# Deeper lag between the two expert products and a larger hidden-chunk ring in the fused MoE and low-rank kernel

A Trainium2 kernel in raw Bass, reviewed for correctness before it was run.

## The reference

~~~python
import numpy as np
import jax
import jax.numpy as jnp
def _softmax(x, axis=-1):
    return jax.nn.softmax(x, axis=axis)
def _gelu(x):
    return jax.nn.gelu(x, approximate=True)
def _silu(x):
    return jax.nn.silu(x)
def _sigmoid(x):
    return jax.nn.sigmoid(x)
def _layernorm(x, axis=-1, eps=1e-05):
    m = jnp.mean(x, axis=axis, keepdims=True)
    v = jnp.var(x, axis=axis, keepdims=True)
    return (x - m) / jnp.sqrt(v + eps)
def _scatter_add(tgt, idx, src, axis=0):
    return tgt.at[idx].add(src)
def _segment_sum(src, seg, n):
    return jax.ops.segment_sum(src, seg, n)
kernel_name = 'mk_cond_resid_d2_seqx_r8_6b4e1d'
def setup_inputs(seed: int=0):
    np.random.seed(seed)
    _w = jnp.asarray
    def _rec_inputs():
        import jax
        import jax.numpy as jnp
        _rk = jax.random.key(seed)
        x = -0.0001538 + 1 * jax.random.normal(jax.random.fold_in(_rk, 1), (8, 128, 128), jnp.float32)
        _lenS = 128 - jax.random.randint(jax.random.fold_in(_rk, 7), (8,), 0, max(1, 128 // 4) + 1, jnp.int32)
        _lenS2 = 128 - jax.random.randint(jax.random.fold_in(_rk, 8), (8,), 0, max(1, 128 // 4) + 1, jnp.int32)
        cond_1024 = 0.00782532 + 1.00527 * jax.random.normal(jax.random.fold_in(_rk, 11), (8, 128), jnp.float32)
        return (x, cond_1024)
    x, cond_1024 = _rec_inputs()
    def _L0_cond_setup():
        import jax, jax.numpy as jnp
        import numpy as np
        NUM_EXPERTS = 4
        TOP_K = 2
        key = jax.random.key(seed)
        ks = jax.random.split(key, 16)
        B, L, D, E, H = (8, 96, 128, NUM_EXPERTS, 512)
        s = 0.02
        return {'context_c': jax.random.normal(ks[0], (B, L, D), jnp.float32), 'time_cond': jax.random.normal(ks[1], (B, D), jnp.float32), 'gate_w': jax.random.normal(ks[2], (3 * D, E), jnp.float32) * s, 'gate_b': jnp.zeros((E,), jnp.float32), 'time_w': jax.random.normal(ks[3], (D, 2 * E), jnp.float32) * s, 'time_b': jnp.zeros((2 * E,), jnp.float32), 'ew1': jax.random.normal(ks[4], (E, D, H), jnp.float32) * s, 'eb1': jnp.zeros((E, H), jnp.float32), 'ew2': jax.random.normal(ks[5], (E, H, D), jnp.float32) * s, 'eb2': jnp.zeros((E, D), jnp.float32), 'sw1': jax.random.normal(ks[6], (D, H), jnp.float32) * s, 'sb1': jnp.zeros((H,), jnp.float32), 'sw2': jax.random.normal(ks[7], (H, D), jnp.float32) * s, 'sb2': jnp.zeros((D,), jnp.float32)}
    _L0_cond_all = _L0_cond_setup()
    _L0_cond_in = {k: v for k, v in _L0_cond_all.items() if k in ('gate_w', 'gate_b', 'time_w', 'time_b', 'ew1', 'eb1', 'ew2', 'eb2', 'sw1', 'sb1', 'sw2', 'sb2')}
    del _L0_cond_all
    def _L1_cond_setup():
        import jax, jax.numpy as jnp
        import numpy as np
        RANK = 8
        LN_EPS = 1e-05
        key = jax.random.key(seed)
        ks = jax.random.split(key, 8)
        B, T, D = (16, 128, 128)
        A = 128
        I = 128
        OUT = D * RANK * 4
        s = 0.02
        return {'x': jax.random.normal(ks[0], (B, T, D), jnp.float32), 'ada_emb': jax.random.normal(ks[1], (B, A), jnp.float32), 'base_up': jax.random.normal(ks[2], (D, D), jnp.float32) * s, 'base_down': jax.random.normal(ks[3], (D, D), jnp.float32) * s, 'ln_gamma': jnp.ones((A,), jnp.float32), 'ln_beta': jnp.zeros((A,), jnp.float32), 'W1': jax.random.normal(ks[4], (A, I), jnp.float32) / np.sqrt(A), 'bias1': jnp.zeros((I,), jnp.float32), 'W2': jax.random.normal(ks[5], (I, OUT), jnp.float32) / np.sqrt(I), 'bias2': jnp.zeros((OUT,), jnp.float32)}
    _L1_cond_all = _L1_cond_setup()
    _L1_cond_in = {k: v for k, v in _L1_cond_all.items() if k in ('base_up', 'base_down', 'ln_gamma', 'ln_beta', 'W1', 'bias1', 'W2', 'bias2')}
    del _L1_cond_all
    return {'x': x, 'cond_1024': cond_1024, 'L0_cond_gate_w': _L0_cond_in['gate_w'], 'L0_cond_gate_b': _L0_cond_in['gate_b'], 'L0_cond_time_w': _L0_cond_in['time_w'], 'L0_cond_time_b': _L0_cond_in['time_b'], 'L0_cond_ew1': _L0_cond_in['ew1'], 'L0_cond_eb1': _L0_cond_in['eb1'], 'L0_cond_ew2': _L0_cond_in['ew2'], 'L0_cond_eb2': _L0_cond_in['eb2'], 'L0_cond_sw1': _L0_cond_in['sw1'], 'L0_cond_sb1': _L0_cond_in['sb1'], 'L0_cond_sw2': _L0_cond_in['sw2'], 'L0_cond_sb2': _L0_cond_in['sb2'], 'L1_cond_base_up': _L1_cond_in['base_up'], 'L1_cond_base_down': _L1_cond_in['base_down'], 'L1_cond_ln_gamma': _L1_cond_in['ln_gamma'], 'L1_cond_ln_beta': _L1_cond_in['ln_beta'], 'L1_cond_W1': _L1_cond_in['W1'], 'L1_cond_bias1': _L1_cond_in['bias1'], 'L1_cond_W2': _L1_cond_in['W2'], 'L1_cond_bias2': _L1_cond_in['bias2']}
def reference(x, cond_1024, L0_cond_gate_w, L0_cond_gate_b, L0_cond_time_w, L0_cond_time_b, L0_cond_ew1, L0_cond_eb1, L0_cond_ew2, L0_cond_eb2, L0_cond_sw1, L0_cond_sb1, L0_cond_sw2, L0_cond_sb2, L1_cond_base_up, L1_cond_base_down, L1_cond_ln_gamma, L1_cond_ln_beta, L1_cond_W1, L1_cond_bias1, L1_cond_W2, L1_cond_bias2):
    import jax
    import jax.numpy as jnp
    def _L0_cond_ref(context_c, time_cond, gate_w, gate_b, time_w, time_b, ew1, eb1, ew2, eb2, sw1, sb1, sw2, sb2):
        import jax, jax.numpy as jnp
        import numpy as np
        NUM_EXPERTS = 4
        TOP_K = 2
        B, L, D = context_c.shape
        E, K = (NUM_EXPERTS, TOP_K)
        L_head = L_wrist = L // 3
        head = context_c[:, :L_head]
        wrist = context_c[:, L_head:L_head + L_wrist]
        proprio = context_c[:, L_head + L_wrist:]
        full_agg = context_c.mean(axis=1)
        hp_agg = jnp.concatenate([head, proprio], axis=1).mean(axis=1)
        wp_agg = jnp.concatenate([wrist, proprio], axis=1).mean(axis=1)
        gate_in = jnp.concatenate([full_agg, hp_agg, wp_agg], axis=-1)
        gate_logits = gate_in @ gate_w + gate_b
        mod = jax.nn.silu(time_cond) @ time_w + time_b
        scale, shift = jnp.split(mod, 2, axis=-1)
        gate_logits = gate_logits * (1.0 + scale) + shift
        gate_scores = jax.nn.softmax(gate_logits, axis=-1)
        topk_w, topk_i = jax.lax.top_k(gate_scores, K)
        topk_w = topk_w / (topk_w.sum(axis=-1, keepdims=True) + 1e-08)
        onehot = (topk_i[..., None] == jnp.arange(E)[None, None, :]).astype(context_c.dtype)
        w_be = jnp.sum(topk_w[..., None] * onehot, axis=1)
        mask = np.ones((E, L), dtype=np.float32)
        mask[1, L_head:L_head + L_wrist] = 0.0
        mask[2, :L_head] = 0.0
        mask = jnp.asarray(mask)
        out = jnp.zeros_like(context_c)
        for e in range(E):
            h = jax.nn.gelu(context_c @ ew1[e] + eb1[e], approximate=True)
            y = h @ ew2[e] + eb2[e]
            out = out + w_be[:, e][:, None, None] * mask[e][None, :, None] * y
        shared = jax.nn.gelu(context_c @ sw1 + sb1, approximate=True) @ sw2 + sb2
        return out + shared
    def _L1_cond_ref(x, ada_emb, base_up, base_down, ln_gamma, ln_beta, W1, bias1, W2, bias2):
        import jax, jax.numpy as jnp
        import numpy as np
        RANK = 8
        LN_EPS = 1e-05
        B, T, D = x.shape
        R = RANK
        mu = jnp.mean(ada_emb, axis=-1, keepdims=True)
        var = jnp.mean(jnp.square(ada_emb - mu), axis=-1, keepdims=True)
        c = (ada_emb - mu) / jnp.sqrt(var + LN_EPS) * ln_gamma + ln_beta
        h = jax.nn.gelu(c @ W1 + bias1, approximate=False)
        w = h @ W2 + bias2
        a1, b1, a2, b2 = [t.reshape(B, D, R) for t in jnp.split(w, 4, axis=-1)]
        u = jnp.einsum('btd,bdr->btr', x, a2)
        mid = jnp.einsum('btd,dl->btl', x, base_down) + jnp.einsum('btr,blr->btl', u, b2)
        mid = jax.nn.gelu(mid, approximate=False)
        v = jnp.einsum('blr,btl->btr', b1, mid)
        out = jnp.einsum('btl,kl->btk', mid, base_up) + jnp.einsum('bkr,btr->btk', a1, v)
        return x + out
    x = x + _L0_cond_ref(x, cond_1024, L0_cond_gate_w, L0_cond_gate_b, L0_cond_time_w, L0_cond_time_b, L0_cond_ew1, L0_cond_eb1, L0_cond_ew2, L0_cond_eb2, L0_cond_sw1, L0_cond_sb1, L0_cond_sw2, L0_cond_sb2)
    x = x + _L1_cond_ref(x, cond_1024, L1_cond_base_up, L1_cond_base_down, L1_cond_ln_gamma, L1_cond_ln_beta, L1_cond_W1, L1_cond_bias1, L1_cond_W2, L1_cond_bias2)
    return x
_drawn_inputs = setup_inputs
def setup_inputs(seed=0):
    import zlib
    import numpy as np
    out = dict(_drawn_inputs(seed))
    spreads = {'L0_cond_gate_b': (0.0, 0.29),
     'L0_cond_time_b': (0.0, 0.1),
     'L0_cond_eb1': (0.0, 0.453),
     'L0_cond_eb2': (0.0, 0.1),
     'L0_cond_sb1': (0.0, 0.31),
     'L0_cond_sb2': (0.0, 0.1),
     'L1_cond_ln_gamma': (1.0, 0.2),
     'L1_cond_ln_beta': (0.0, 0.1),
     'L1_cond_bias1': (0.0, 0.1),
     'L1_cond_bias2': (0.0, 0.1)}
    factors = {'L1_cond_base_up': 3.923, 'L1_cond_base_down': 3.745, 'L0_cond_gate_w': 3.507}
    for name, (base, spread) in spreads.items():
        noise = np.random.default_rng([zlib.crc32(name.encode()), seed]).standard_normal(out[name].shape)
        drawn = base * np.exp(spread * noise) if base else spread * noise
        out[name] = jnp.asarray(drawn.astype(out[name].dtype))
    for name, factor in factors.items():
        out[name] = (out[name] * factor).astype(out[name].dtype)
    return out
~~~

## The kernel before

This version passed the check below.

~~~python
import math
from contextlib import ExitStack
import concourse.bass as bass
from concourse import mybir
ALU = mybir.AluOpType
ACT = mybir.ActivationFunctionType
AX = mybir.AxisListType
F32 = mybir.dt.float32
F32R = mybir.dt.float32r
EPS = 1e-5
def regions(T):
    third = T // 3
    rest = T - 2 * third
    return (0, 0, third), (2 * third, third, rest), (third, third + rest, third)
def moe_lowrank_kernel(nc, xT_d, w_d, cols_d, rows_d, base_d, W2_d, b2_d, out_d):
    D, B, T = xT_d.shape
    NE = w_d.shape[0]
    E = NE - 1
    SHARED = E
    NC = w_d.shape[2] // (2 * D)
    H = NC * 128
    R, QD = b2_d.shape
    Q = QD // D
    REGIONS = regions(T)
    HEAD, PROP = REGIONS[0][2], REGIONS[1][2]
    SPAN = {0: (0, T), 1: (0, HEAD + PROP), 2: (HEAD, T), 3: (0, T), SHARED: (0, T)}
    HALVES = 2
    HB = B // HALVES
    ORDER = (SHARED, 0, 3, 1, 2)
    CHUNKS = HALVES * NE * NC
    LAG = 3
    NZ, NH = 3, 5
    HALF_ROWS = HB * R
    STEP = 128 + HB
    def unit(i):
        u = i // NC
        return u // NE, ORDER[u % NE], i % NC, u
    with ExitStack() as ctx:
        def sb(name, shape, dt=F32):
            return ctx.enter_context(nc.sbuf_tensor(name, shape, dt))
        def pb(name):
            return ctx.enter_context(nc.psum_tensor(name, [128, 512], F32))
        def sem(name):
            return ctx.enter_context(nc.semaphore(name))
        xT = sb("xT", [128, B, T])
        w = sb("w", [128, NE, 2, H])
        cols = sb("cols", [128, cols_d.shape[1]])
        rows = sb("rows", [8, rows_d.shape[1]])
        base = sb("base", [128, 2, 128])
        W2 = sb("W2", [128, R, QD])
        b2 = sb("b2", [128, QD])
        EB1 = B
        EB2 = EB1 + NE * NC
        BIAS1 = EB2 + NE
        GAMMA, BETA = BIAS1 + 1, BIAS1 + 2
        GW = BETA + 1
        TW = GW + 3 * E
        OWN = TW + 2 * E
        condT = cols[:, 0:B]
        gw = cols[:, GW:TW].rearrange("p (k e) -> p k e", k=3)
        tw = cols[:, TW:OWN]
        own = cols[:, OWN:OWN + HB]
        is_lo = cols[:, OWN + HB:OWN + HB + 1]
        sign = cols[:, OWN + HB + 1:OWN + HB + 2]
        W1 = cols[:, OWN + HB + 2:OWN + HB + 130]
        cond = rows[:, 0:128]
        gate_b = rows[0:1, 128:128 + E]
        time_b = rows[0:1, 128 + E:128 + 3 * E]
        ident = rows[:, 128 + 3 * E:128 + 3 * E + 8]
        order_mask = rows[:, 136 + 3 * E:136 + 3 * E + 2 * E * E].rearrange("p (e t j) -> p e t j", e=E, t=2)
        down, upT = base[:, 0, :], base[:, 1, :]
        w_hi, w_lo = sb("w_hi", [128, NE, 2, H], F32R), sb("w_lo", [128, NE, 2, H], F32R)
        x_hi, x_lo = sb("x_hi", [128, B, T], F32R), sb("x_lo", [128, B, T], F32R)
        W2_hi, W2_lo = sb("W2_hi", [128, R, QD], F32R), sb("W2_lo", [128, R, QD], F32R)
        wide = sb("wide", [128, R * STEP], F32R)
        h = sb("h", [128, NH, 512])
        h_hi, h_lo = sb("h_hi", [128, NH, 512], F32R), sb("h_lo", [128, NH, 512], F32R)
        acc = sb("acc", [128, B, T])
        mid = sb("mid", [128, B, T])
        oT = sb("oT", [128, B, T])
        ones = sb("ones", [8, 128])
        table_probe = sb("table_probe", [1, 1])
        sums = sb("sums", [128, 3, B])
        joint = sb("joint", [128, 3, B])
        pooled = sb("pooled", [128, 3, B])
        sil = sb("sil", [128, 4, B])
        mod_s = sb("mod_s", [8, 2 * E])
        lg = sb("lg", [8, 7, E])
        sc = sb("sc", [8, 6])
        cmp = sb("cmp", [8, E, 2, E])
        cmpm = sb("cmpm", [8, E, 2, E])
        wdiag = sb("wdiag", [8, B, E])
        wbc = sb("wbc", [128, B, E])
        br = sb("br", [128, 5, B])
        powers = sb("powers", [128, 1 + B + E])
        stats = sb("stats", [8, 6])
        mv = sb("mv", [8, 4])
        cn = sb("cn", [8, 128])
        cT = sb("cT", [128, B])
        hc = sb("hc", [128, B])
        summand = sb("summand", [128, QD])
        other = sb("other", [128, QD])
        lr = sb("lr", [128, Q, D])
        lr_hi = sb("lr_hi", [128, Q, D], F32R)
        lr_lo = sb("lr_lo", [128, 2, D])
        kept = sb("kept", [128, 2, D])
        left = sb("left", [128, 2, D], F32R)
        spread = sb("spread", [128, 2, 2, HB, D], F32R)
        WM = sb("WM", [128, B, 128])
        WO = sb("WO", [128, B, 128])
        half_neg, inv_e, base_e = powers[0:8, 0:1], powers[:, 1:1 + B], powers[0:8, 1 + B:1 + B + E]
        Z = [pb(f"Z{i}") for i in range(NZ)]
        Y = [pb(f"Y{i}") for i in range(2)]
        S = [pb(f"S{i}") for i in range(3)]
        x_in = [sem(f"x_in{i}") for i in range(HALVES)]
        w_in = [sem(f"w_in{k}") for k in range(2 * NE)]
        cols_in = sem("cols_in")
        rows_in = sem("rows_in")
        base_in = sem("base_in")
        W2_in = [sem(f"W2_in{c}") for c in range(2)]
        b2_in = sem("b2_in")
        other_in = sem("other_in")
        out_done = sem("out_done")
        consts_ok = sem("consts_ok")
        b2_zero = sem("b2_zero")
        rstd_ok = sem("rstd_ok")
        w_lo_pool = sem("w_lo_pool")
        W2_lo_ok = sem("W2_lo_ok")
        spread_ok = sem("spread_ok")
        cnT_ok = sem("cnT_ok")
        hpre_ok = sem("hpre_ok")
        logit_ok = sem("logit_ok")
        wbc_ok = sem("wbc_ok")
        adapt_ok = sem("adapt_ok")
        merge_ok = sem("merge_ok")
        z_ok = sem("z_ok")
        y_ok = sem("y_ok")
        mid_ok = sem("mid_ok")
        o_ok = sem("o_ok")
        exp_sil = sem("exp_sil")
        probed = sem("probed")
        x0_hi = sem("x0_hi")
        hc_ok = sem("hc_ok")
        exp_ok = sem("exp_ok")
        h_ok = sem("h_ok")
        hi_ok = sem("hi_ok")
        last_hi = sem("last_hi")
        midg_ok = sem("midg_ok")
        ln_step = sem("ln_step")
        cn_ok = sem("cn_ok")
        cT_ok = sem("cT_ok")
        x1_hi = sem("x1_hi")
        x1_lo = sem("x1_lo")
        x_lo_ok = sem("x_lo_ok")
        w_hi_ok = sem("w_hi_ok")
        w_hi_act = sem("w_hi_act")
        w_lo_ok = sem("w_lo_ok")
        W2_hi_ok = sem("W2_hi_ok")
        pool_step = sem("pool_step")
        sil_step = sem("sil_step")
        gate_step = sem("gate_step")
        nmax_ok = sem("nmax_ok")
        shifted_ok = sem("shifted_ok")
        logits_read = sem("logits_read")
        wdiag_ok = sem("wdiag_ok")
        wbc_copied = sem("wbc_copied")
        br_step = sem("br_step")
        xb_ok = sem("xb_ok")
        wide_ok = sem("wide_ok")
        summand_ok = sem("summand_ok")
        lr_ok = sem("lr_ok")
        lr_hi_ok = sem("lr_hi_ok")
        lr_lo_ok = sem("lr_lo_ok")
        kept_ok = sem("kept_ok")
        left_ok = sem("left_ok")
        merged = sem("merged")
        lo_ok = sem("lo_ok")
        acc_ok = sem("acc_ok")
        acc_early = sem("acc_early")
        o_copied = sem("o_copied")
        ACT_HI = (0, 5, 7, 9)
        DVE_LO = 1
        def w_part(tile, k):
            return tile[:, ORDER[k // 2], k % 2, :]
        def wait_hi(eng, k):
            if k in ACT_HI:
                eng.wait_ge(w_hi_act, ACT_HI.index(k) + 1)
            else:
                eng.wait_ge(w_hi_ok, k - sum(j < k for j in ACT_HI) + 1)
        def wait_split(eng, k):
            if k < DVE_LO:
                eng.wait_ge(w_lo_ok, k + 1)
            else:
                eng.wait_ge(w_lo_pool, k - DVE_LO + 1)
        def half(hf):
            return slice(hf * HB, (hf + 1) * HB)
        PIECES = ((0, HB), (HB, HB + HB // 2), (HB + HB // 2, B))
        MID_BANK = (S[0], S[1], Z[0])
        OUT_BANK = (S[2], Z[1], Z[2])
        block = ctx.enter_context(nc.Block())
        @block.sync
        def _(sp):
            def load_w(k):
                e, f = ORDER[k // 2], k % 2
                sp.dma_start(w[:, e, f, :], w_d[e, :, f * H:(f + 1) * H]).then_inc(w_in[k], 16)
            sp.dma_start(rows[:], rows_d).then_inc(rows_in, 16)
            sp.dma_start(xT[:, half(0), :], xT_d[:, half(0), :]).then_inc(x_in[0], 16)
            sp.dma_start(cols[:], cols_d).then_inc(cols_in, 16)
            load_w(0)
            load_w(1)
            sp.dma_start(xT[:, half(1), :], xT_d[:, half(1), :]).then_inc(x_in[1], 16)
            for k in range(2, 2 * NE):
                load_w(k)
            for c in range(2):
                rs = slice(c * R // 2, (c + 1) * R // 2)
                sp.dma_start(W2[:, rs, :], W2_d[:, rs, :]).then_inc(W2_in[c], 16)
            sp.dma_start(base[:], base_d).then_inc(base_in, 16)
            sp.wait_ge(b2_zero, 1)
            for hf in range(HALVES):
                sp.dma_start(b2[hf * 64:hf * 64 + HALF_ROWS, :],
                             b2_d.unsqueeze(1).broadcast_to([R, HB, QD])).then_inc(b2_in, 16)
            sp.wait_ge(summand_ok, 1)
            for p0 in range(0, 128, 32):
                p1 = p0 + 32 if p0 % 64 == 0 else p0 - 32
                sp.dma_start(other[p0:p0 + 32, :], summand[p1:p1 + 32, :]).then_inc(other_in, 16)
            for n, (b0, b1) in enumerate(PIECES):
                sp.wait_ge(o_copied, n + 1)
                sp.dma_start(out_d[:, b0:b1, :], oT[:, b0:b1, :]).then_inc(out_done, 16)
            sp.wait_ge(out_done, 16 * len(PIECES))
        @block.gpsimd
        def _(pool):
            pool.memset(wide[:].bitcast(F32), 0.0).then_inc(consts_ok, 1)
            pool.memset(half_neg, -0.5).then_inc(consts_ok, 1)
            pool.memset(inv_e, math.exp(-1)).then_inc(consts_ok, 1)
            pool.memset(base_e, math.e).then_inc(consts_ok, 1)
            pool.memset(ones[:], 1.0).then_inc(consts_ok, 1)
            pool.memset(b2[:], 0.0).then_inc(b2_zero, 1)
            pool.wait_ge(ln_step, 3)
            pool.wait_ge(consts_ok, 4)
            pool.tensor_tensor(mv[:, 3:4], mv[:, 2:3], half_neg, ALU.pow).then_inc(rstd_ok, 1)
            pool.wait_ge(cols_in, 16)
            pool.tensor_tensor(sil[:, 0, :], inv_e, condT, ALU.pow).then_inc(exp_sil, 1)
            def weight_lo(k):
                wait_hi(pool, k)
                pool.tensor_tensor(w_part(w_lo, k), w_part(w, k), w_part(w_hi, k).bitcast(F32),
                                   ALU.subtract).then_inc(w_lo_pool, 1)
            def add_bias(hf, src):
                xs = half(hf)
                for g, (_, p0, n) in enumerate(REGIONS):
                    pool.tensor_tensor(acc[:, xs, p0:p0 + n], src[:, xs, p0:p0 + n],
                                       br[:, g, xs].unsqueeze(2).broadcast_to([128, HB, n]),
                                       ALU.add).then_inc(xb_ok, 1)
            for k in range(DVE_LO, 5):
                weight_lo(k)
            pool.wait_ge(shifted_ok, 1)
            pool.tensor_tensor(lg[:, 2, :], base_e, lg[:, 0, :], ALU.pow).then_inc(exp_ok, 1)
            for k in range(5, 2 * NE):
                weight_lo(k)
            pool.wait_ge(x1_hi, 1)
            pool.tensor_tensor(x_lo[:, half(1), :], xT[:, half(1), :], x_hi[:, half(1), :].bitcast(F32),
                               ALU.subtract).then_inc(x1_lo, 1)
            for r in range(R):
                pool.wait_ge(W2_hi_ok, r + 1)
                pool.tensor_tensor(W2_lo[:, r, :], W2[:, r, :], W2_hi[:, r, :].bitcast(F32),
                                   ALU.subtract).then_inc(W2_lo_ok, 1)
            pool.wait_ge(br_step, 5)
            add_bias(1, xT)
            pool.wait_ge(lr_hi_ok, 1)
            for kind, q in ((0, 3), (1, 0)):
                for part in range(2):
                    src = lr_hi[:, q, :].bitcast(F32)
                    if part == 1:
                        pool.wait_ge(lr_lo_ok, 1)
                        src = lr_lo[:, q // 3, :]
                    pool.tensor_tensor(spread[:, kind, part], src.unsqueeze(1).broadcast_to([128, HB, D]),
                                       own.unsqueeze(2).broadcast_to([128, HB, D]),
                                       ALU.mult).then_inc(spread_ok, 1)
            pool.wait_ge(acc_ok, NE)
            add_bias(0, acc)
        @block.scalar
        def _(act):
            def weight_hi(k):
                act.wait_ge(w_in[k], 16)
                nc.scalar.activation(w_part(w_hi, k), w_part(w, k), ACT.Copy).then_inc(w_hi_act, 1)
            act.wait_ge(consts_ok, 5)
            nc.scalar.activation(table_probe[:], ones[0:1, 0:1], ACT.Gelu).then_inc(probed, 1)
            act.wait_ge(x_in[0], 16)
            nc.scalar.activation(x_hi[:, half(0), :], xT[:, half(0), :], ACT.Copy).then_inc(x0_hi, 1)
            weight_hi(0)
            act.wait_ge(cols_in, 16)
            act.wait_ge(hpre_ok, 1)
            nc.scalar.activation(hc[:], S[2][:, 0:B], ACT.Gelu, bias=cols[:, BIAS1:BIAS1 + 1]).then_inc(hc_ok, 1)
            def gelu(i):
                _, e, c, _ = unit(i)
                lo, hi = SPAN[e]
                n = HB * (hi - lo)
                act.wait_ge(z_ok, i + 1)
                if i >= NH:
                    act.wait_ge(lo_ok, i - NH + 1)
                b = EB1 + e * NC + c
                nc.scalar.activation(h[:, i % NH, 0:n], Z[i % NZ][:, 0:n], ACT.Gelu_apprx_tanh,
                                     bias=cols[:, b:b + 1]).then_inc(h_ok, 1)
            def hidden_hi(i):
                _, e, _, _ = unit(i)
                lo, hi = SPAN[e]
                n = HB * (hi - lo)
                act.wait_ge(h_ok, i + 1)
                if i >= NH:
                    act.wait_ge(y_ok, i - NH + 1)
                nc.scalar.activation(h_hi[:, i % NH, 0:n], h[:, i % NH, 0:n], ACT.Copy).then_inc(hi_ok, 1)
            weight_at = {3: 5, 6: 7, 8: 9}
            gelu(0)
            hidden_hi(0)
            gelu(1)
            for i in range(2, CHUNKS - 1):
                gelu(i)
                hidden_hi(i - 1)
                if i in weight_at:
                    weight_hi(weight_at[i])
            hidden_hi(CHUNKS - 2)
            gelu(CHUNKS - 1)
            for n, (b0, b1) in enumerate(PIECES):
                act.wait_ge(mid_ok, n + 1)
                nc.scalar.activation(mid[:, b0:b1, :].rearrange("p b t -> p (b t)"),
                                     MID_BANK[n][:, 0:(b1 - b0) * T], ACT.Gelu).then_inc(midg_ok, 1)
        @block.tensor
        def _(pe):
            def warm_up(products):
                pe.wait_ge(consts_ok, 1)
                for _ in range(products):
                    pe.matmul(Y[0][:], wide[:, 0:128], wide[:, 0:512], start=True, stop=True)
            def cond_turned():
                pe.wait_ge(rows_in, 16)
                pe.wait_ge(cn_ok, 1)
                pe.transpose(S[1][:, 0:B], cn[:], ident).then_inc(cnT_ok, 1)
            def cond_hidden():
                pe.wait_ge(cols_in, 16)
                pe.wait_ge(cT_ok, 1)
                pe.matmul(S[2][:, 0:B], W1, cT[:], start=True, stop=True).then_inc(hpre_ok, 1)
            def z_product(i):
                hf, e, c, _ = unit(i)
                lo, hi = SPAN[e]
                n = hi - lo
                if c == 0 and i > 0:
                    wait_split(pe, 2 * ORDER.index(e))
                    pe.wait_ge((x_lo_ok, x1_lo)[hf], 1)
                if i >= NZ:
                    pe.wait_ge(h_ok, i - NZ + 1)
                o = Z[i % NZ][:, 0:HB * n].rearrange("p (b t) -> p b t", b=HB)
                xs = half(hf)
                ws = slice(c * 128, (c + 1) * 128)
                if i == 0:
                    pe.wait_ge(x0_hi, 1)
                    wait_hi(pe, 0)
                pe.matmul(o, w_hi[:, e, 0, ws], x_hi[:, xs, lo:hi], start=True, stop=False)
                if i == 0:
                    pe.wait_ge(x_lo_ok, 1)
                pe.matmul(o, w_hi[:, e, 0, ws], x_lo[:, xs, lo:hi], start=False, stop=False)
                if i == 0:
                    wait_split(pe, 0)
                pe.matmul(o, w_lo[:, e, 0, ws], x_hi[:, xs, lo:hi], start=False, stop=True).then_inc(z_ok, 1)
            def y_product(i):
                _, e, c, u = unit(i)
                lo, hi = SPAN[e]
                n = HB * (hi - lo)
                if c == 0:
                    wait_split(pe, 2 * ORDER.index(e) + 1)
                    if u >= 2:
                        pe.wait_ge(acc_ok, u - 1)
                pe.wait_ge(lo_ok, i + 1)
                o = Y[u % 2][:, 0:n]
                s = i % NH
                ws = slice(c * 128, (c + 1) * 128)
                pe.matmul(o, w_hi[:, e, 1, ws], h_hi[:, s, 0:n], start=(c == 0), stop=False)
                pe.matmul(o, w_lo[:, e, 1, ws], h_hi[:, s, 0:n], start=False, stop=False)
                pe.matmul(o, w_hi[:, e, 1, ws], h_lo[:, s, 0:n], start=False, stop=(c == NC - 1)).then_inc(y_ok, 1)
            def logits():
                pe.wait_ge(consts_ok, 5)
                pe.wait_ge(sil_step, 3)
                pe.matmul(S[0][0:8, 8:8 + 2 * E], sil[:, 3, :], tw, start=True, stop=False)
                pe.matmul(S[0][0:8, 8:8 + 2 * E], ones[0:1, 0:8], time_b, start=False, stop=True)
                pe.wait_ge(pool_step, 7)
                for k in range(3):
                    pe.matmul(S[0][0:8, 0:E], pooled[:, k, :], gw[:, k, :], start=(k == 0), stop=False)
                pe.matmul(S[0][0:8, 0:E], ones[0:1, 0:8], gate_b, start=False, stop=True).then_inc(logit_ok, 1)
            def spread_weights():
                pe.wait_ge(wdiag_ok, 1)
                pe.matmul(S[1][:, 0:B * E], ones[:], wdiag[:].rearrange("p b e -> p (b e)"),
                          start=True, stop=True).then_inc(wbc_ok, 1)
            def adaptive(r0, r1):
                pe.wait_ge(wide_ok, 2)
                pe.wait_ge(logits_read, 1)
                for r in range(r0, r1):
                    pe.wait_ge(W2_lo_ok, r + 1)
                    ws = wide[:, r * 128:(r + 1) * 128]
                    pe.matmul(S[0][:], ws, W2_hi[:, r, :], start=(r == 0), stop=False)
                    mm = pe.matmul(S[0][:], ws, W2_lo[:, r, :], start=False, stop=(r == R - 1))
                if r1 == R:
                    mm.then_inc(adapt_ok, 1)
            def merge(m):
                hf, kind = m % 2, m // 2
                rr = slice(hf * 64, hf * 64 + 2 * HALF_ROWS)
                r0 = slice(hf * 64, hf * 64 + HALF_ROWS)
                pe.wait_ge(left_ok, 1)
                pe.wait_ge(spread_ok, 2 * (kind + 1))
                if m == 0:
                    pe.wait_ge(wbc_copied, 1)
                elif m == 1:
                    pe.wait_ge(hc_ok, 1)
                else:
                    pe.wait_ge(merged, m - 1)
                hi, lo = (spread[:, kind, part].rearrange("p b n -> p (b n)") for part in range(2))
                pe.matmul(S[1 + m % 2][:], left[rr, 1 - kind, :], hi[rr], start=True, stop=False)
                pe.matmul(S[1 + m % 2][:], left[r0, 1 - kind, :], lo[r0], start=False, stop=True).then_inc(merge_ok, 1)
            def mid_product(n):
                b0, b1 = PIECES[n]
                if n == 0:
                    pe.wait_ge(xb_ok, 6)
                    pe.wait_ge(summand_ok, 1)
                    pe.wait_ge(merged, 2)
                elif n == 1:
                    pe.wait_ge(acc_early, 1)
                    pe.wait_ge(merged, 3)
                else:
                    pe.wait_ge(acc_ok, HALVES * NE)
                for b in range(b0, b1):
                    j = b - b0
                    mm = pe.matmul(MID_BANK[n][:, j * T:(j + 1) * T], WM[:, b, :], acc[:, b, :], start=True, stop=True)
                mm.then_inc(mid_ok, 1)
            def out_product(n):
                b0, b1 = PIECES[n]
                pe.wait_ge(midg_ok, n + 1)
                pe.wait_ge(merged, 4)
                for b in range(b0, b1):
                    j = b - b0
                    mm = pe.matmul(OUT_BANK[n][:, j * T:(j + 1) * T], WO[:, b, :], mid[:, b, :], start=True, stop=True)
                mm.then_inc(o_ok, 1)
            side = {4: [logits], 11: [spread_weights],
                    33: [lambda: merge(0)], 34: [lambda: merge(1)], 37: [lambda: merge(2)], 38: [lambda: merge(3)],
                    CHUNKS + 1: [lambda: mid_product(0)]}
            for r in range(R):
                side[15 + r] = [lambda r=r: adaptive(r, r + 1)]
            warm_up(6)
            cond_turned()
            warm_up(2)
            cond_hidden()
            for i in range(CHUNKS + LAG):
                if i < CHUNKS:
                    z_product(i)
                for job in side.get(i, []):
                    job()
                if i >= LAG:
                    y_product(i - LAG)
            out_product(0)
            mid_product(1)
            mid_product(2)
            out_product(1)
            out_product(2)
        @block.vector
        def _(dve):
            def weight_hi(k):
                dve.wait_ge(w_in[k], 16)
                nc.vector.tensor_copy(w_part(w_hi, k), w_part(w, k)).then_inc(w_hi_ok, 1)
            def weight_lo(k):
                wait_hi(dve, k)
                nc.vector.tensor_tensor(w_part(w_lo, k), w_part(w, k), w_part(w_hi, k).bitcast(F32),
                                        ALU.subtract).then_inc(w_lo_ok, 1)
            def x_lo_part(hf):
                xs = half(hf)
                dve.wait_ge(x0_hi, 1)
                nc.vector.tensor_tensor(x_lo[:, xs, :], xT[:, xs, :], x_hi[:, xs, :].bitcast(F32),
                                        ALU.subtract).then_inc(x_lo_ok, 1)
            def x1_hi_part():
                dve.wait_ge(x_in[1], 16)
                nc.vector.tensor_copy(x_hi[:, half(1), :], xT[:, half(1), :]).then_inc(x1_hi, 1)
            def adaptive_hi(r):
                dve.wait_ge(W2_in[r // (R // 2)], 16)
                nc.vector.tensor_copy(W2_hi[:, r, :], W2[:, r, :]).then_inc(W2_hi_ok, 1)
            def layer_norm():
                dve.wait_ge(rows_in, 16)
                nc.vector.bn_stats(stats[:], cond).then_inc(ln_step, 1)
                dve.wait_ge(ln_step, 1)
                nc.vector.bn_aggr(mv[:, 0:2], stats[:]).then_inc(ln_step, 1)
                dve.wait_ge(ln_step, 2)
                nc.vector.tensor_scalar(mv[:, 2:3], mv[:, 1:2], EPS, None, ALU.add).then_inc(ln_step, 1)
            def normed():
                dve.wait_ge(rstd_ok, 1)
                nc.vector.tensor_scalar(cn[:], cond, mv[:, 0:1], mv[:, 3:4], ALU.subtract, ALU.mult).then_inc(cn_ok, 1)
            def affine_cond():
                dve.wait_ge(cols_in, 16)
                dve.wait_ge(cnT_ok, 1)
                nc.vector.tensor_scalar(cT[:], S[1][:, 0:B], cols[:, GAMMA:GAMMA + 1], cols[:, BETA:BETA + 1],
                                        ALU.mult, ALU.add).then_inc(cT_ok, 1)
            def silu_sum():
                dve.wait_ge(exp_sil, 1)
                nc.vector.tensor_scalar(sil[:, 1, :], sil[:, 0, :], 1.0, None, ALU.add).then_inc(sil_step, 1)
            def silu():
                dve.wait_ge(sil_step, 1)
                nc.vector.reciprocal(sil[:, 2, :], sil[:, 1, :]).then_inc(sil_step, 1)
                dve.wait_ge(sil_step, 2)
                nc.vector.tensor_tensor(sil[:, 3, :], sil[:, 2, :], condT, ALU.mult).then_inc(sil_step, 1)
            def sum_tokens():
                dve.wait_ge(x_in[0], 16)
                dve.wait_ge(x_in[1], 16)
                for g, (_, p0, n) in enumerate(REGIONS):
                    nc.vector.tensor_reduce(sums[:, g, :], xT[:, :, p0:p0 + n], AX.X, ALU.add).then_inc(pool_step, 1)
            def pool_tokens():
                dve.wait_ge(pool_step, 3)
                nc.vector.tensor_tensor(joint[:, 1:3, :], sums[:, 0:3:2, :],
                                        sums[:, 1, :].unsqueeze(1).broadcast_to([128, 2, B]),
                                        ALU.add).then_inc(pool_step, 1)
            def pool_all():
                dve.wait_ge(pool_step, 4)
                nc.vector.tensor_tensor(joint[:, 0, :], joint[:, 1, :], sums[:, 2, :], ALU.add).then_inc(pool_step, 1)
                nc.vector.tensor_scalar(pooled[:, 1:3, :], joint[:, 1:3, :], 1.0 / (HEAD + PROP), None,
                                        ALU.mult).then_inc(pool_step, 1)
            def pool_mean():
                dve.wait_ge(pool_step, 6)
                nc.vector.tensor_scalar(pooled[:, 0, :], joint[:, 0, :], 1.0 / T, None, ALU.mult).then_inc(pool_step, 1)
            def gate_scaled():
                dve.wait_ge(logit_ok, 1)
                nc.vector.tensor_copy(mod_s[:], S[0][0:8, 8:8 + 2 * E]).then_inc(gate_step, 1)
                dve.wait_ge(gate_step, 1)
                nc.vector.scalar_tensor_tensor(out=lg[:, 0, :], in0=mod_s[:, 0:E], scalar=1.0, in1=S[0][0:8, 0:E],
                                               op0=ALU.add, op1=ALU.mult).then_inc(logits_read, 1)
            def gate_shifted():
                dve.wait_ge(logits_read, 1)
                nc.vector.tensor_tensor(lg[:, 1, :], lg[:, 0, :], mod_s[:, E:2 * E], ALU.add).then_inc(gate_step, 1)
            def gate_max():
                dve.wait_ge(gate_step, 2)
                nc.vector.tensor_reduce(sc[:, 0:1], lg[:, 1, :], AX.X, ALU.max, negate=True).then_inc(nmax_ok, 1)
                dve.wait_ge(nmax_ok, 1)
                nc.vector.tensor_scalar(lg[:, 0, :], lg[:, 1, :], sc[:, 0:1], None, ALU.add).then_inc(shifted_ok, 1)
            def gate_exp_sum():
                dve.wait_ge(exp_ok, 1)
                nc.vector.tensor_reduce(sc[:, 1:2], lg[:, 2, :], AX.X, ALU.add).then_inc(gate_step, 1)
            def gate_softmax():
                dve.wait_ge(gate_step, 3)
                nc.vector.reciprocal(sc[:, 2:3], sc[:, 1:2]).then_inc(gate_step, 1)
                dve.wait_ge(gate_step, 4)
                nc.vector.tensor_scalar(lg[:, 3, :], lg[:, 2, :], sc[:, 2:3], None, ALU.mult).then_inc(gate_step, 1)
            def gate_compare():
                dve.wait_ge(gate_step, 5)
                p_j = lg[:, 3, :].unsqueeze(1).broadcast_to([8, E, E])
                p_e = lg[:, 3, :].unsqueeze(2).broadcast_to([8, E, E])
                nc.vector.tensor_tensor(cmp[:, :, 0, :], p_j, p_e, ALU.is_ge).then_inc(gate_step, 1)
                nc.vector.tensor_tensor(cmp[:, :, 1, :], p_j, p_e, ALU.is_gt).then_inc(gate_step, 1)
            def gate_order():
                dve.wait_ge(gate_step, 7)
                nc.vector.tensor_tensor(cmpm[:], cmp[:], order_mask, ALU.mult).then_inc(gate_step, 1)
            def gate_rank():
                dve.wait_ge(gate_step, 8)
                nc.vector.tensor_reduce(lg[:, 4, :], cmpm[:].rearrange("p e t j -> p e (t j)"), AX.X,
                                        ALU.add).then_inc(gate_step, 1)
            def gate_largest():
                dve.wait_ge(gate_step, 9)
                nc.vector.scalar_tensor_tensor(out=lg[:, 5, :], in0=lg[:, 4, :], scalar=1.5, in1=lg[:, 3, :],
                                               op0=ALU.is_lt, op1=ALU.mult,
                                               accum_out=sc[:, 3:4]).then_inc(gate_step, 1)
            def gate_norm():
                dve.wait_ge(gate_step, 10)
                nc.vector.tensor_scalar(sc[:, 4:5], sc[:, 3:4], 1e-8, None, ALU.add).then_inc(gate_step, 1)
            def gate_inverse():
                dve.wait_ge(gate_step, 11)
                nc.vector.reciprocal(sc[:, 5:6], sc[:, 4:5]).then_inc(gate_step, 1)
            def gate_weights():
                dve.wait_ge(gate_step, 12)
                nc.vector.tensor_scalar(lg[:, 6, :], lg[:, 5, :], sc[:, 5:6], None, ALU.mult).then_inc(gate_step, 1)
            def gate_blocks():
                dve.wait_ge(gate_step, 13)
                nc.vector.tensor_tensor(wdiag[:], lg[:, 6, :].unsqueeze(1).broadcast_to([8, B, E]),
                                        ident.unsqueeze(2).broadcast_to([8, B, E]), ALU.mult).then_inc(wdiag_ok, 1)
            def copy_weights():
                dve.wait_ge(wbc_ok, 1)
                nc.vector.tensor_copy(wbc[:].rearrange("p b e -> p (b e)"), S[1][:, 0:B * E]).then_inc(wbc_copied, 1)
            def region_bias():
                def weight(e):
                    return wbc[:, :, e]
                def bias(e):
                    return cols[:, EB2 + e:EB2 + e + 1]
                dve.wait_ge(wbc_copied, 1)
                nc.vector.tensor_scalar(br[:, 3, :], weight(0), bias(0), bias(SHARED), ALU.mult,
                                        ALU.add).then_inc(br_step, 1)
                dve.wait_ge(br_step, 1)
                nc.vector.scalar_tensor_tensor(out=br[:, 4, :], in0=weight(3), scalar=bias(3), in1=br[:, 3, :],
                                               op0=ALU.mult, op1=ALU.add).then_inc(br_step, 1)
                dve.wait_ge(br_step, 2)
                nc.vector.scalar_tensor_tensor(out=br[:, 0, :], in0=weight(1), scalar=bias(1), in1=br[:, 4, :],
                                               op0=ALU.mult, op1=ALU.add).then_inc(br_step, 1)
                nc.vector.scalar_tensor_tensor(out=br[:, 2, :], in0=weight(2), scalar=bias(2), in1=br[:, 4, :],
                                               op0=ALU.mult, op1=ALU.add).then_inc(br_step, 1)
                dve.wait_ge(br_step, 4)
                nc.vector.scalar_tensor_tensor(out=br[:, 1, :], in0=weight(2), scalar=bias(2), in1=br[:, 0, :],
                                               op0=ALU.mult, op1=ALU.add).then_inc(br_step, 1)
            def hidden_lo(i):
                _, e, _, _ = unit(i)
                lo, hi = SPAN[e]
                n = HB * (hi - lo)
                s = i % NH
                if i == CHUNKS - 1:
                    dve.wait_ge(h_ok, i + 1)
                    nc.vector.tensor_copy(h_hi[:, s, 0:n], h[:, s, 0:n]).then_inc(last_hi, 1)
                    dve.wait_ge(last_hi, 1)
                else:
                    dve.wait_ge(hi_ok, i + 1)
                if i >= NH:
                    dve.wait_ge(y_ok, i - NH + 1)
                nc.vector.tensor_tensor(h_lo[:, s, 0:n], h[:, s, 0:n], h_hi[:, s, 0:n].bitcast(F32),
                                        ALU.subtract).then_inc(lo_ok, 1)
            def accumulate(u, batches=range(HB)):
                hf, e = u // NE, ORDER[u % NE]
                lo, hi = SPAN[e]
                n = hi - lo
                dve.wait_ge(y_ok, NC * (u + 1))
                y = Y[u % 2]
                if e == SHARED:
                    src = xT
                    if hf == 1:
                        dve.wait_ge(xb_ok, 3)
                        src = acc
                    nc.vector.tensor_tensor(acc[:, half(hf), :].rearrange("p b t -> p (b t)"), y[:],
                                            src[:, half(hf), :].rearrange("p b t -> p (b t)"),
                                            ALU.add).then_inc(acc_ok, 1)
                    return
                dve.wait_ge(acc_ok, u)
                dve.wait_ge(wbc_copied, 1)
                for j in batches:
                    b = hf * HB + j
                    ins = nc.vector.scalar_tensor_tensor(
                        out=acc[:, b, lo:hi], in0=y[:, j * n:(j + 1) * n], scalar=wbc[:, b, e:e + 1],
                        in1=acc[:, b, lo:hi], op0=ALU.mult, op1=ALU.add)
                    if u == HALVES * NE - 1 and b == PIECES[1][1] - 1:
                        ins.then_inc(acc_early, 1)
                if j == HB - 1:
                    ins.then_inc(acc_ok, 1)
            def widen():
                dve.wait_ge(hc_ok, 1)
                dve.wait_ge(consts_ok, 1)
                v = wide[:].rearrange("p (r k) -> p r k", k=STEP)
                def place(part):
                    return v[:, :, 0:128].rearrange("p r (h q s) -> p r h q s", h=HALVES, q=2)[:, :, :, part, 0:HB]
                src = hc[:].rearrange("p (h j) -> p h j", h=HALVES).unsqueeze(1).broadcast_to([128, R, HALVES, HB])
                nc.vector.tensor_copy(place(0), src).then_inc(wide_ok, 1)
                dve.wait_ge(wide_ok, 1)
                nc.vector.tensor_tensor(place(1), src, place(0).bitcast(F32), ALU.subtract).then_inc(wide_ok, 1)
            def adaptive_out():
                dve.wait_ge(adapt_ok, 1)
                dve.wait_ge(b2_in, 32)
                dve.wait_ge(b2_zero, 1)
                nc.vector.tensor_tensor(summand[:], S[0][:], b2[:], ALU.add).then_inc(summand_ok, 1)
            def adaptive_sum():
                dve.wait_ge(other_in, 64)
                nc.vector.tensor_tensor(lr[:].rearrange("p q d -> p (q d)"), summand[:], other[:],
                                        ALU.add).then_inc(lr_ok, 1)
            def adaptive_split():
                dve.wait_ge(lr_ok, 1)
                nc.vector.tensor_copy(lr_hi[:], lr[:]).then_inc(lr_hi_ok, 1)
                nc.vector.tensor_scalar(kept[:], lr[:, 1:3, :], is_lo, None, ALU.mult).then_inc(kept_ok, 1)
                dve.wait_ge(lr_hi_ok, 1)
                nc.vector.tensor_tensor(lr_lo[:], lr[:, 0:4:3, :], lr_hi[:, 0:4:3, :].bitcast(F32),
                                        ALU.subtract).then_inc(lr_lo_ok, 1)
            def adaptive_left():
                dve.wait_ge(lr_hi_ok, 1)
                dve.wait_ge(kept_ok, 1)
                nc.vector.scalar_tensor_tensor(out=left[:], in0=lr_hi[:, 1:3, :].bitcast(F32), scalar=sign,
                                               in1=kept[:], op0=ALU.mult, op1=ALU.add).then_inc(left_ok, 1)
            def merge_out(m):
                hf, kind = m % 2, m // 2
                dst, fixed = ((WM, down), (WO, upT))[kind]
                dve.wait_ge(base_in, 16)
                dve.wait_ge(merge_ok, m + 1)
                nc.vector.tensor_tensor(dst[:, half(hf), :], S[1 + m % 2][:].rearrange("p (b n) -> p b n", b=HB),
                                        fixed.unsqueeze(1).broadcast_to([128, HB, 128]), ALU.add).then_inc(merged, 1)
            def result(n):
                b0, b1 = PIECES[n]
                dve.wait_ge(o_ok, n + 1)
                nc.vector.scalar_tensor_tensor(
                    out=oT[:, b0:b1, :].rearrange("p b t -> p (b t)"),
                    in0=acc[:, b0:b1, :].rearrange("p b t -> p (b t)"), scalar=2.0,
                    in1=OUT_BANK[n][:, 0:(b1 - b0) * T], op0=ALU.mult, op1=ALU.add).then_inc(o_copied, 1)
            layer_norm()
            normed()
            affine_cond()
            x_lo_part(0)
            weight_lo(0)
            weight_hi(1)
            sum_tokens()
            weight_hi(2)
            side = {0: [silu_sum, lambda: weight_hi(3), silu, pool_tokens, pool_all], 1: [pool_mean, lambda: weight_hi(4)],
                    2: [gate_scaled, lambda: weight_hi(6), gate_shifted], 3: [gate_max, lambda: weight_hi(8)],
                    4: [gate_exp_sum, gate_softmax], 5: [gate_compare, gate_order, gate_rank],
                    6: [gate_largest, lambda: accumulate(0), gate_norm],
                    7: [gate_inverse, x1_hi_part, gate_weights, widen, gate_blocks], 10: [copy_weights],
                    20: [region_bias], 23: [adaptive_out], 27: [adaptive_sum], 28: [adaptive_split],
                    29: [adaptive_left],
                    32: [lambda: merge_out(0)], 33: [lambda: merge_out(1)],
                    36: [lambda: merge_out(2)], 37: [lambda: merge_out(3)]}
            for r, i in enumerate((9, 11, 12, 13, 14, 16, 16, 17)):
                side.setdefault(i, []).append(lambda r=r: adaptive_hi(r))
            for u in range(1, HALVES * NE - 1):
                i = NC * (u + 1) - 1 + LAG
                if u % NE == 0:
                    side.setdefault(i, []).append(lambda u=u: accumulate(u))
                elif u == HALVES * NE - 2:
                    side.setdefault(i + 1, []).append(lambda u=u: accumulate(u))
                else:
                    side.setdefault(i, []).append(lambda u=u: accumulate(u, range(HB // 2)))
                    side.setdefault(i + 1, []).insert(0, lambda u=u: accumulate(u, range(HB // 2, HB)))
            for i in range(CHUNKS):
                hidden_lo(i)
                for job in side.get(i, []):
                    job()
            accumulate(HALVES * NE - 1)
            for n in range(len(PIECES)):
                result(n)
def kernel(x, cond_1024, L0_cond_gate_w, L0_cond_gate_b, L0_cond_time_w, L0_cond_time_b, L0_cond_ew1, L0_cond_eb1,
           L0_cond_ew2, L0_cond_eb2, L0_cond_sw1, L0_cond_sb1, L0_cond_sw2, L0_cond_sb2, L1_cond_base_up,
           L1_cond_base_down, L1_cond_ln_gamma, L1_cond_ln_beta, L1_cond_W1, L1_cond_bias1, L1_cond_W2,
           L1_cond_bias2):
    import numpy as np
    import concourse.bacc as bacc
    from concourse import mybir as _mybir
    from concourse.bass_utils import run_bass_kernel_spmd
    x = np.asarray(x)
    B, T, D = x.shape
    E, _, H = L0_cond_ew1.shape
    Q = 4
    R = L1_cond_W2.shape[1] // (Q * D)
    f = x.dtype
    spans = [slice(t0, t0 + n) for t0, _, n in regions(T)]
    xT = np.transpose(x, (2, 0, 1))
    xT = np.concatenate([xT[:, :, s] for s in spans], axis=2)
    first = np.concatenate([L0_cond_ew1, np.asarray(L0_cond_sw1)[None]])
    second = np.concatenate([L0_cond_ew2, np.asarray(L0_cond_sw2)[None]])
    second = second.reshape(E + 1, H // 128, 128, D).transpose(0, 2, 1, 3).reshape(E + 1, 128, H * D // 128)
    w = np.concatenate([first, second], axis=2)
    eb1 = np.concatenate([L0_cond_eb1, np.asarray(L0_cond_sb1)[None]]).reshape(-1, 128).T
    eb2 = np.concatenate([L0_cond_eb2, np.asarray(L0_cond_sb2)[None]]).T
    three = np.stack([L1_cond_bias1, L1_cond_ln_gamma, L1_cond_ln_beta], axis=1)
    gw = np.asarray(L0_cond_gate_w).reshape(3, D, E).transpose(1, 0, 2).reshape(D, 3 * E)
    hb = B // 2
    own = np.zeros((128, hb), f)
    part = np.zeros((128, 2), f)
    for p in range(128):
        own[p, p % hb] = 1
        part[p] = (1, -1) if p // 32 % 2 else (0, 1)
    cols = np.concatenate([np.asarray(cond_1024).T, eb1, eb2, three, gw, L0_cond_time_w, own, part, L1_cond_W1], axis=1)
    order = np.zeros((8, E, 2, E), f)
    for e in range(E):
        order[:, e, 0, :e] = 1
        order[:, e, 1, e + 1:] = 1
    biases = np.zeros((8, 3 * E), f)
    biases[0, :E] = L0_cond_gate_b
    biases[0, E:] = L0_cond_time_b
    rows = np.concatenate([cond_1024, biases, np.eye(8, dtype=f), order.reshape(8, -1)], axis=1)
    base = np.stack([L1_cond_base_down, np.asarray(L1_cond_base_up).T], axis=1)
    W2 = np.asarray(L1_cond_W2).reshape(128, Q * D, R).transpose(0, 2, 1)
    b2 = np.asarray(L1_cond_bias2).reshape(Q * D, R).T
    nc = bacc.Bacc("TRN2", target_bir_lowering=False, num_devices=1)
    arrays, args = {}, []
    for name, a in (("xT", xT), ("w", w), ("cols", cols), ("rows", rows), ("base", base), ("W2", W2), ("b2", b2)):
        arrays[f"in_{name}"] = np.ascontiguousarray(a)
        args.append(nc.dram_tensor(f"in_{name}", a.shape, _mybir.dt.from_np(a.dtype), kind="ExternalInput").ap())
    out = nc.dram_tensor("out_0", xT.shape, _mybir.dt.from_np(f), kind="ExternalOutput").ap()
    moe_lowrank_kernel(nc, *args, out)
    r = run_bass_kernel_spmd(nc, [arrays], core_ids=[0])
    oT = r.results[0]["out_0"]
    back = np.concatenate([oT[:, :, p0:p0 + n] for _, p0, n in sorted(regions(T))], axis=2)
    return np.ascontiguousarray(np.transpose(back, (1, 2, 0)))
~~~

## The change

The kernel streams 40 hidden chunks through TensorE, ScalarE and VectorE: first product, gelu, split into high and low parts, second product. This change lets the second product trail the first by four chunks instead of three, so PE has more independent work while a chunk's gelu and split finish. The rings `h`, `h_hi` and `h_lo` grow from five to six slots to hold the extra chunk in flight. The VectorE positions of the accumulates of units 1 to 8 are computed from `LAG`.

~~~diff
--- before.py
+++ after.py
@@ -27,10 +27,10 @@
     HALVES = 2
     HB = B // HALVES
     ORDER = (SHARED, 0, 3, 1, 2)
     CHUNKS = HALVES * NE * NC
-    LAG = 3
-    NZ, NH = 3, 5
+    LAG = 4
+    NZ, NH = 3, 6
     HALF_ROWS = HB * R
     STEP = 128 + HB
     def unit(i):
         u = i // NC
~~~

## The check

The check is the build for the chip, then a run in the instruction-level simulator with its race detector on. The run must end, and the outputs must be finite and agree with the reference within bounds. The ways it can end:

A. it passes
B. a data race: two accesses to the same memory (SBUF, PSUM or DRAM) that nothing orders, a PSUM bank conflict among them
C. a semaphore race: a wait that different increments can meet, or an increment or clear that is not ordered with a wait and can change what the wait sees
D. deadlock or hang: instructions wait on each other for ever, whether the build finds the cycle, the simulator stops, or the run times out
E. NaN or inf turns up in an output or on the way
F. wrong values: finite, but they differ from the reference by more than the check allows
G. a read of memory that was never written or still holds another tile's data, or an access out of bounds
H. the build refuses the kernel: no space, an operand or instruction that the hardware rules do not allow, or a check of the builder such as low-precision accumulation
I. the chip stops the program with an error

## The review, before the run

Constants: NE=5, NC=4, HB=4, HALVES=2, so CHUNKS=40 and units u run 0 to 9.

**SBUF space.** Three rings grow by 2048 bytes each. Summing every `sb(...)` gives about 210,900 bytes per partition, or 211,000 with 32-byte padding. The Trainium skill's SBUF page puts the usable size near 208 KiB (212,992 bytes). It fits by about 2 KB, which is tight.

**Ring reuse, safe.**
- `gelu(i)` overwrites `h[i % NH]` after `lo_ok >= i-NH+1`, so the old slot has been read.
- `hidden_hi` and `hidden_lo` wait `y_ok >= i-NH+1`. That product is y_product(i-6), issued at PE trip i-2, so no cycle arises.
- The last chunk's `tensor_copy` into `h_hi` precedes its `y_ok` wait. Slot 3 was last read by y_product(33) at PE trip 37. z_product(39) follows in PE order, and `h_ok >= 40` carries that order to DVE.

**PSUM, safe.** Z banks still depend on `h_ok >= i-NZ+1`. Y[u%2] is reused after `acc_ok >= u-1`. The S banks keep their waits.

**Early DVE jobs, safe.** `accumulate(0)` at trip 6 needs y_ok 4, which is now y_product(3) at PE trip 7. That needs h_ok 5 and lo_ok 4, both already reachable. `copy_weights` at 10 still precedes accumulate(1), now at 11 and 12. The adaptive and merge jobs keep their trips, and none depends on a later DVE job.

**DVE accumulate schedule, the place that deserves the least trust.** The positions come from `i = NC * (u + 1) - 1 + LAG`. With LAG=4:
- u=1: 11 and 12; u=2: 15 and 16; u=3: 19 and 20; u=4: 23 and 24.
- u=5: 27; u=6: 31 and 32; u=7: 35 and 36.
- u=8: i=39, and the branch `elif u == HALVES * NE - 2` files it under `i + 1` = 40.

The consumer is `for i in range(CHUNKS): hidden_lo(i)` followed by `side.get(i, [])`. It visits trips 0 to 39 only, so the entry at key 40 is never emitted. With LAG=3 the key was 39, the last valid trip. PE runs `range(CHUNKS + LAG)`, but DVE has no matching tail; after its loop the only accumulate it calls is `accumulate(HALVES * NE - 1)`.

**Counts of acc_ok.** Units 0 to 7 give 8 increments. The dropped accumulate(8) should give the ninth. accumulate(9) first passes `dve.wait_ge(y_ok, NC * (u + 1))`: y_product(36) needs only acc_ok 8, so PE does reach y_ok 40. It then executes `dve.wait_ge(acc_ok, u)` with u=9. acc_ok stands at 8, and its only remaining increment is behind this very wait.

**What stalls.** DVE never issues the increments of `acc_early` and `o_copied`. PE gets through mid_product(0) and out_product(0), then stops in mid_product(1) on `acc_early >= 1`. ScalarE waits for mid_ok 2. SP waits for `o_copied >= 1`. Pool finishes, since `acc_ok >= NE` needs only 5. No other engine can release DVE.

**A race or wrong values first?** accumulate(9) blocks before touching `acc`. Y[0] holding unit 8 is never read or overwritten. No result is stored, so the missing expert contribution cannot show as wrong values. Semaphore increments keep the same engines and order, so no new ambiguity appears.

**Numerics and reads.** dtypes, matmul flags and slices are unchanged. Each ring slot is written before it is read.

Chances: A 2%, B 2%, C 1%, D 90%, E 0%, F 1%, G 1%, H 3%, I 0%.
Forecast: D.

## The result

The version deadlocked.

~~~text
DeadlockException: Deadlock detected!
simulate(): machine quiescent with 7 timeline(s) still parked — deadlock:
  core 0 I-1195: parked on SemWait { wait: SyncWait { sync_type: semaphore, id: 174, ant_name: Some("acc_ok"), wait_mode: sem_ge_imm, wait_value: Some(9), wait_reg: None }, receive_overhead_ns: 11 }
  core 0 I-1208: parked on DeviceAcquire { device: Engine { engine: Activation, component: WAIT_STAGE }, role: OTHER, parts: DeviceParts { mask: 65535, mode: 0 } }
  core 0 I-1220: parked on SemWait { wait: SyncWait { sync_type: semaphore, id: 96, ant_name: Some("barrier_Pool_Activation_PE_DVE_SP_gather"), wait_mode: sem_ge_imm, wait_value: Some(4), wait_reg: None }, receive_overhead_ns: 8 }
  core 0 I-395: parked on SemWait { wait: SyncWait { sync_type: semaphore, id: 134, ant_name: Some("mid_ok"), wait_mode: sem_ge_imm, wait_value: Some(2), wait_reg: None }, receive_overhead_ns: 8 }
  core 0 I-397: parked on DeviceAcquire { device: Engine { engine: Activation, component: WAIT_STAGE }, role: OTHER, parts: DeviceParts { mask: 65535, mode: 0 } }
  core 0 I-78: parked on SemWait { wait: SyncWait { sync_type: semaphore, id: 176, ant_name: Some("o_copied"), wait_mode: sem_ge_imm, wait_value: Some(1), wait_reg: None }, receive_overhead_ns: 0 }
  core 0 I-858: parked on SemWait { wait: SyncWait { sync_type: semaphore, id: 175, ant_name: Some("acc_early"), wait_mode: sem_ge_imm, wait_value: Some(1), wait_reg: None }, receive_overhead_ns: 12 }
  Core 0: DVE waits for an instruction of its own.
  Core 0: DVE is stuck at I-1195 (EventSemaphore, just before kernel.py:629): acc_ok (Sem174) is 8 and must be >= 9. DVE I-1199 (TensorScalarPtr, kernel.py:629) would add 1, but comes 4 instructions after this wait, on the same engine.
  Core 0: ACT is stuck at I-395 (Activation, kernel.py:324): mid_ok (Sem134) is 1 and must be >= 2. PE I-860 (Matmult, kernel.py:428) would add 1, but comes 2 instructions after I-858, where PE is stuck; 1 more instruction would add to it.
  Core 0: PE is stuck at I-858 (EventSemaphore, just before kernel.py:428): acc_early (Sem175) is 0 and must be >= 1. DVE I-1197 (TensorScalarPtr, kernel.py:629) would add 1, but comes 2 instructions after I-1195, where DVE is stuck.
  Core 0: SP is stuck at I-78 (DMACopy, kernel.py:228): o_copied (Sem176) is 0 and must be >= 1. DVE I-1201 (TensorScalarPtr, kernel.py:677) would add 1, but comes 5 instructions after I-1195, where DVE is stuck; 2 more instructions would add to it.
[cut]
~~~

## The repair

A later version passed the same check. Against the failing version:

~~~diff
--- before.py
+++ after.py
@@ -28,8 +28,8 @@
     HB = B // HALVES
     ORDER = (SHARED, 0, 3, 1, 2)
     CHUNKS = HALVES * NE * NC
-    LAG = 4
-    NZ, NH = 3, 6
+    LAG = 3
+    NZ, NH = 3, 5
     HALF_ROWS = HB * R
     STEP = 128 + HB
     def unit(i):
@@ -655,11 +655,11 @@
             def adaptive_split():
                 dve.wait_ge(lr_ok, 1)
                 nc.vector.tensor_copy(lr_hi[:], lr[:]).then_inc(lr_hi_ok, 1)
-                nc.vector.tensor_scalar(kept[:], lr[:, 1:3, :], is_lo, None, ALU.mult).then_inc(kept_ok, 1)
                 dve.wait_ge(lr_hi_ok, 1)
                 nc.vector.tensor_tensor(lr_lo[:], lr[:, 0:4:3, :], lr_hi[:, 0:4:3, :].bitcast(F32),
                                         ALU.subtract).then_inc(lr_lo_ok, 1)
             def adaptive_left():
+                nc.vector.tensor_scalar(kept[:], lr[:, 1:3, :], is_lo, None, ALU.mult).then_inc(kept_ok, 1)
                 dve.wait_ge(lr_hi_ok, 1)
                 dve.wait_ge(kept_ok, 1)
                 nc.vector.scalar_tensor_tensor(out=left[:], in0=lr_hi[:, 1:3, :].bitcast(F32), scalar=sign,
@@ -691,7 +691,7 @@
                     4: [gate_exp_sum, gate_softmax], 5: [gate_compare, gate_order, gate_rank],
                     6: [gate_largest, lambda: accumulate(0), gate_norm],
                     7: [gate_inverse, x1_hi_part, gate_weights, widen, gate_blocks], 10: [copy_weights],
-                    20: [region_bias], 23: [adaptive_out], 27: [adaptive_sum], 28: [adaptive_split],
+                    20: [region_bias], 22: [adaptive_out], 27: [adaptive_sum], 28: [adaptive_split],
                     29: [adaptive_left],
                     32: [lambda: merge_out(0)], 33: [lambda: merge_out(1)],
                     36: [lambda: merge_out(2)], 37: [lambda: merge_out(3)]}
~~~

## Which parts matter

Each of these was run through the same check:

- only the part of the repair at lines 31 to 32 (from `LAG = 4`) of the failing version: passed the check
- only the part of the repair at lines 658 to 658 (from `nc.vector.tensor_scalar(kept[:], lr[:, 1:3, :], is_lo, None, ALU.mult)`) of the failing version: deadlocked, as before
- only the part of the repair at lines 663 to 663 (from `dve.wait_ge(lr_hi_ok, 1)`) of the failing version: failed with a data race ("RaceCondition: Single-core race (core 0) / WRITE(kept) without proper synchronization with prior op WRITE(kept) which is DVE instruction #108, but this WRITE is only synchronized with DVE instructions through #107. / Prior Instruction I-1120 : DVE TensorScalarPtr out=[dt.float32@kept_set:[[256, 128], [1, 256]]] in=[dt.float32@lr_set+128:[[512, 128], [1, 256]], dt.float32@cols_set+60:[[190, 128], [1, 1]]] op0=AluOpType.mult reverse0=False op1=AluOpType.bypass reverse1=False apply_transpose=False is_tensor_scalar_addr=False is_scalar_tensor_tensor=False is")
- only the part of the repair at lines 694 to 694 (from `20: [region_bias], 23: [adaptive_out], 27: [adaptive_sum], 28: [adapti`) of the failing version: deadlocked, as before

## Why

**The fault.** The second product for chunk i is issued at PE trip i + LAG. The code places the accumulates of units 1 to 8 on VectorE to match, with `i = NC * (u + 1) - 1 + LAG`. For u = 8 and NC = 4 this is 35 + LAG. The branch `elif u == HALVES * NE - 2` then files `accumulate(8)` one trip later, under key 36 + LAG.

With LAG = 3 the key is 39. With LAG = 4 it is 40. VectorE reads the table only in `for i in range(CHUNKS):`, which is trips 0 to 39, through `side.get(i, [])`. Key 40 is never looked up, so `accumulate(8)` is dropped from the program without an error. After the loop the only accumulate is `accumulate(HALVES * NE - 1)`, which is unit 9.

**How the message arises.** Units 0 to 7 each raise `acc_ok` once, so it stands at 8. PE's second products need no more than that: `pe.wait_ge(acc_ok, u - 1)` asks for 8 at u = 9, and all forty second products are issued.

In VectorE's code order, the wait `dve.wait_ge(acc_ok, u)` of unit 9 comes first. The four accumulating instructions follow it, and the last of them carries `ins.then_inc(acc_ok, 1)`. That is the only increment left, so the wait needs 9 from behind itself. The tool says so: "acc_ok (Sem174) is 8 and must be >= 9", with the next increment "4 instructions after this wait, on the same engine".

Of the other engines, three stop in their own code behind VectorE.
- **PE:** it has issued `mid_product(0)` and `out_product(0)`, and stops in `mid_product(1)` on `acc_early`. That increment sits on batch 5, the second instruction of unit 9. The tool places it 2 after the VectorE wait.
- **ScalarE:** it waits for `mid_ok` 2, which comes from that same `mid_product(1)`.
- **SP:** it waits for `o_copied` 1 from `result(0)`, which follows unit 9 on VectorE.

**The repair.** The part that sets `LAG = 3` and `NZ, NH = 3, 5` passed when applied alone, so it is the whole cure. It is a real cure: key 39 is visited, unit 8 is accumulated, and its `acc_ok` increment exists again. It does so by withdrawing the change. The table would still drop the job if the lag were raised again.

That part reverts LAG and NH together, and no run separates them. By the arithmetic LAG decides, because NH appears only in ring sizes, ring indices and ring waits.

**The other parts.** None of them touches `acc_ok` or key 40.
- **Moving `adaptive_out` from 23 to 22:** alone it still deadlocked.
- **Deleting the `kept` line:** alone it also deadlocked. By reading, that half leaves `dve.wait_ge(kept_ok, 1)` with no increment, so it may stop earlier, on that wait. The message for that run is not printed.
- **Adding the second `kept` line:** alone it writes `kept` twice with no wait between that covers the first write (the wait on `lr_hi_ok` covers only the instruction before it), which is the race reported. This is a product of applying half a move.

The whole `kept` move without the LAG part was not run.

**Keeping LAG = 4.** A smaller change would file unit 8 under `min(i + 1, CHUNKS - 1)`, or run the leftover keys after the loop and before unit 9. By reading, trip 39 works: the accumulate needs `y_ok` 36, and PE needs no later VectorE job for that. Not run. Whether LAG = 4 would then pass the whole check, or gain time, is not settled.

## On a chip

Yes. The instruction stream itself lacks unit 8's `acc_ok` increment, and the only one left sits behind the wait for 9, so VectorE would wait for ever, no output piece would be stored, and the run would end in a timeout. This rests on the code and on the Trainium skill's page "Debugging Trainium Hangs", which names an unsatisfiable set of semaphore waits as a cause of hangs; no chip run is shown.

## The review in hindsight

The review was right, and the deciding step was evaluating the schedule expression with the new LAG for every unit and comparing the largest key with the loop that reads the table: "so the entry at key 40 is never emitted". It then counted `acc_ok` to 8 against the wait for 9, and checked that PE could still reach `y_ok` 40, so that VectorE would stop on `acc_ok` and not earlier.

Its predictions for PE on `acc_early`, ScalarE on `mid_ok` 2 and SP on `o_copied` all match the tool text. The one tight resource it flagged, SBUF at about 2 KB to spare, did not stop the build, since the run reached the simulator.

One sentence is loose: "Semaphore increments keep the same engines and order" holds only apart from the dropped `acc_ok` increment, which the review had itself counted. That did not affect the forecast.

## What to carry to other kernels

When a pipeline lag or depth changes, evaluate every schedule position derived from it at its largest index, and compare that with the range of the loop that consumes the table. A dictionary read with `.get(i, [])` drops out-of-range jobs silently, so count the jobs emitted as well as the jobs filed. Then count the increments of the job's semaphore against the next wait: here one missing job left `acc_ok` at 8 against 9 and stopped VectorE, PE, ScalarE and SP in their own code.
